# A change to a kernel

A Trainium2 kernel in raw Bass. Each change is traced through the code before it is run; then its result is given, and at the end why.

## The inputs

From the reference program:

~~~python
kernel_name = 'mk_prb_d2_jaxref_r4_4f7185'
~~~

The reference program's inputs, by name, type and shape:

~~~text
L0_attn_x: float32 [16, 512, 256]
L0_attn_Wq: float32 [1024, 256]
L0_attn_Wk: float32 [1024, 256]
L0_attn_Wv: float32 [1024, 256]
L0_attn_Wa: float32 [1024, 256]
L0_attn_ba: float32 [1024]
L0_attn_Wb: float32 [16, 256]
L0_attn_bb: float32 [16]
L0_attn_Wg: float32 [1024, 256]
L0_attn_Wo: float32 [256, 1024]
L0_attn_qcw: float32 [1024, 1, 4]
L0_attn_qcb: float32 [1024]
L0_attn_kcw: float32 [1024, 1, 4]
L0_attn_kcb: float32 [1024]
L0_attn_vcw: float32 [1024, 1, 4]
L0_attn_vcb: float32 [1024]
L0_attn_ln_w: float32 [64]
L0_attn_ln_b: float32 [64]
L0_ffn_W_base: float32 [256, 256]
L0_ffn_b_base: float32 [256]
L0_ffn_gate_W: float32 [10, 256]
L0_ffn_gate_b: float32 [10]
L0_ffn_lora_down: float32 [10, 4, 256]
L0_ffn_lora_up: float32 [10, 256, 4]
L1_attn_w_qkv: float32 [256, 768]
L1_attn_b_qkv: float32 [768]
L1_attn_w_out: float32 [256, 256]
L1_attn_b_out: float32 [256]
L1_ffn_kernel: float32 [256, 256]
L1_ffn_bias: float32 [256]
L1_ffn_a: float32 [256, 16]
L1_ffn_b: float32 [16, 256]
~~~

## The kernel

This version passes the check below. Parts that the changes do not touch are left out, as marked.

~~~python
import numpy as np
import concourse.bass as bass
from concourse import mybir
from contextlib import ExitStack
B, T, HID = 16, 512, 256
H, DK, DV, TAPS = 16, 64, 64, 4
HD = H * DV
C = 16
GB = 8
GROUPS = B // GB
P = GB * C
STEPS = (T // C) * GROUPS
HP = H // 2
MT = 3 * HD // 128
ROW = DV + C
SLOT = DV + 2 * C
E, R = 10, 4
ER = E * R
EPS = 1e-5
F_BANKS = 2
F_START, F_USES, F2_USES = 14, 12, 4
def front1_use(s):
    return 4 * s if isinstance(s, int) and s < 2 else F_START + F_USES * (s - 2)
def cross_use(s):
# ... lines 25 to 36 stand in the diff
Y_BANKS = 3
STATE_AFTER_TAPS = (9, 12, 14, 16)
HALF, TAIL = C // 2, 3
HALF_START, HALF_END = (3, 4), (1, 2)
def token_ops(k):
    w = HALF - 1 - k
    return 1 + (0 if w == 0 else 1 + (w if w <= TAIL else 2))
TOKENS_OPS = sum(token_ops(k) for k in range(HALF))
FIRST_HALF_OPS = HALF_START[0] + TOKENS_OPS + HALF_END[0]
SOLVE_OPS = FIRST_HALF_OPS + HALF_START[1] + TOKENS_OPS + HALF_END[1]
def solved(r):
    return (FIRST_HALF_OPS if r >= HALF else 0) + HALF_START[r // HALF] + sum(map(token_ops, range(r % HALF))) + 1
DECAY_OPS, EB_OPS, ROWS_OPS = HALF + 1, HALF + 2, HALF + 4
def accumulated(r):
    return ROWS_OPS + (1 if r >= HALF else 0) + 3 * (r + 1)
POOL_OPS = accumulated(C - 1)
RSQRT_STEPS = 3
NORM_OPS = 6 + 2 * RSQRT_STEPS
H1, D1 = 16, 16
NT = T // 128
PARTS = 3
PAIRS = [(q, k) for q in range(PARTS) for k in range(PARTS - q)]
ROWS = D1 * len(PAIRS)
QK_TILES = 2 * H1 // 8
RSQRT_MAGIC = float(0x5F3759DF)
ROUND = 1.5 * 2.0 ** 23
f32 = mybir.dt.float32
bf16 = mybir.dt.bfloat16
i32 = mybir.dt.int32
u32 = mybir.dt.uint32
ALU = mybir.AluOpType
ACT = mybir.ActivationFunctionType
AX = mybir.AxisListType
def due(value):
    return not isinstance(value, int) or value > 0
def state_part(u):
    return 2 * (u // 4) + u % 2, u // 2 % 2
def held(engine, passed):
    engine.sem_inc(passed, 1)
def rsqrt_ops(nc, y, v, t, link):
    link(nc.vector.tensor_scalar(t.bitcast(i32), v.bitcast(i32), 1, None, ALU.logical_shift_right))
    link(nc.vector.tensor_scalar(y.bitcast(i32), t.bitcast(i32), -1.0, RSQRT_MAGIC, ALU.mult, ALU.add))
    for _ in range(3):
        link(nc.vector.tensor_tensor(t, y, y, ALU.mult))
        link(nc.vector.tensor_tensor(t, t, v, ALU.mult))
        link(nc.vector.tensor_scalar(t, t, -0.5, 1.5, ALU.mult, ALU.add))
        link(nc.vector.tensor_tensor(y, y, t, ALU.mult))
def dma_of(sems, n, g, ahead, each=16):
    return sems[(g + ahead) % GROUPS], each * (n + (g + ahead) // GROUPS + 1)
def slot_loop(nc, engine, slot, first, last, loop):
    for s in range(first, loop[0]):
        slot(s, (s - s % 2) // 2, s % 2, s, s)
    with nc.Fori(0, (loop[1] - loop[0] + 1) // 2, engines=[engine.engine], hint_back_edge=True) as i:
        for g in range(2):
            slot(2 * i + (loop[0] + g), i + loop[0] // 2, g, loop[0], loop[1])
    for s in range(loop[1] + 1, last + 1):
        slot(s, (s - s % 2) // 2, s % 2, s, s)
def layer0_recurrence(nc, ins, o_dram):
    def dram(name, shape):
        return nc.dram_tensor(name, shape, f32).ap()
    prod_dram = [dram(f"prod_dram{g}", [GB * 4, P, ROW]) for g in range(GROUPS)]
    v_dram = [dram(f"v_dram{g}", [C, GB, H, DV]) for g in range(GROUPS)]
    a_dram = [dram(f"a_dram{g}", [C, GB, H, DV]) for g in range(GROUPS)]
    beta_dram = [dram(f"beta_dram{g}", [GB, H, C]) for g in range(GROUPS)]
    upd_dram = [dram(f"upd_dram{g}", [GB, H, C, DV]) for g in range(GROUPS)]
    e_dram = [dram(f"e_dram{g}", [GB, H, HALF, DV]) for g in range(GROUPS)]
    x_dram = [dram(f"x_dram{g}", [C, GB, H, DV]) for g in range(GROUPS)]
    decay_dram = [dram(f"decay_dram{g}", [2, GB * HP, DV]) for g in range(GROUPS)]
    x = ins["L0_attn_x"]
    with ExitStack() as ctx:
        def sb(name, shape, dt=f32):
            return ctx.enter_context(nc.sbuf_tensor(name, shape, dt))
        def ps(name, shape):
# ... lines 110 to 145 left out
        xk = sb("xk", [128, C, DV])
        sc = sb("sc", [128, 2, HP, 2 * C])
# ... lines 148 to 167 left out
        f_filled, f_freed = sem("f_filled"), sem("f_freed")
# ... lines 169 to 175 left out
        e_wr, xe_in, x_wr, xk_in = ([sem(f"{name}{g}") for g in range(GROUPS)] for name in ("e_wr", "xe_in", "x_wr", "xk_in"))
        a_wr, beta_wr, v_wr, p_wr, qp_in, kp_in, vb_in, ab_in, nb_in, upd_wr, xd_in, dec_wr, db_in, o_wr = (
            [sem(f"{name}{g}") for g in range(GROUPS)] for name in
            ("a_wr", "beta_wr", "v_wr", "p_wr", "qp_in", "kp_in", "vb_in", "ab_in", "nb_in", "upd_wr", "xd_in",
             "dec_wr", "db_in", "o_wr"))
        solve_chain, pool_chain = sem("solve_chain"), sem("pool_chain")
        decayed = sem("decayed")
        sp_passed, pool_passed, pe_passed, dve_passed = map(sem, ("sp_passed", "pool_passed", "pe_passed", "dve_passed"))
        FIRST, LOOP, LAST = -4, (4, STEPS - 5), STEPS
        block = ctx.enter_context(nc.Block())
        def valid(lo, hi):
            return 0 <= lo and hi < STEPS
        def updates(lo, hi):
            return 0 <= lo and hi < STEPS - GROUPS
        @block.sync
        def _(sp):
            for tile, src in (
                (wqkv[:], ins["wqkv"].rearrange("(k p) n -> p k n", p=128)),
                (wa[:], ins["wa"].rearrange("(k p) n -> p k n", p=128)),
                (wbeta[:], ins["wbeta"].rearrange("(k p) n -> p k n", p=128)),
                (ba[:], ins["L0_attn_ba"].rearrange("(a n) -> a n", a=1)),
                (bb[:], ins["L0_attn_bb"].rearrange("(n a) -> n a", a=1)),
                (conv_w[:], ins["conv_w"]),
                (conv_b[:], ins["conv_b"]),
            ):
                sp.dma_start(tile, src).then_inc(consts_in, 16)
            def load_x(n, g):
                src = x[GB * g:GB * g + GB].rearrange("b (n t) c -> n b t c", t=C)
                sp.dma_start(xt[:], src[bass.ds(n, 1)]).then_inc(x_in[g], 16)
            def slot(s, n, g, lo, hi):
                o = 1 - g
                if updates(lo - 1, hi - 1):
                    t = s - 1
                    sp.wait_ge(*dma_of(upd_wr, n, g, -1))
                    held(sp, sp_passed)
                    if due(8 * t):
                        sp.wait_ge(d_filled, 8 * t)
                        held(sp, sp_passed)
                    for b in range(GB):
                        sp.dma_start(xd[C * b:C * b + C, :, b % 2, :],
                                     upd_dram[o][b].rearrange("h t i -> t h i")).then_inc(xd_in[o], 16)
                if valid(lo - 1, hi - 1):
                    sp.wait_ge(pool_chain, POOL_OPS * s)
                    held(sp, sp_passed)
                    dst = o_dram.rearrange("(n t) b h i -> n t b h i", t=C)[:, :, GB * o:GB * o + GB]
                    sp.dma_start(dst[bass.ds(n - 1 + g, 1)].rearrange("o t b h i -> (o b h) t i"), qp[:, o, :, 0:DV]).then_inc(o_wr[o], 16)
                if valid(lo + 1, hi + 1):
                    if due(SOLVE_OPS * s):
                        sp.wait_ge(solve_chain, SOLVE_OPS * s)
                        held(sp, sp_passed)
                    sp.wait_ge(*dma_of(a_wr, n, g, 1))
                    held(sp, sp_passed)
                    sp.dma_start(ab[:, o], a_dram[o].rearrange("t b h i -> (b h) t i")).then_inc(ab_in[o], 16)
                    sp.wait_ge(*dma_of(beta_wr, n, g, 1))
                    held(sp, sp_passed)
                    sp.dma_start(nb[:, o], beta_dram[o].rearrange("b h t -> (b h) t")).then_inc(nb_in[o], 16)
                if updates(lo, hi):
                    sp.wait_ge(pool_chain, POOL_OPS * s + DECAY_OPS)
                    held(sp, sp_passed)
                    if due(dma_of(db_in, n, g, -2, 32)[1]):
                        sp.wait_ge(*dma_of(db_in, n, g, -2, 32))
                        held(sp, sp_passed)
                    sp.dma_start(decay_dram[g].rearrange("two m i -> m two i"), acb[:]).then_inc(dec_wr[g], 16)
                if valid(lo, hi):
                    sp.wait_ge(solve_chain, SOLVE_OPS * s + FIRST_HALF_OPS)
                    held(sp, sp_passed)
                    if due(dma_of(xe_in, n, g, -2, 16 * GB)[1]):
                        sp.wait_ge(*dma_of(xe_in, n, g, -2, 16 * GB))
                        held(sp, sp_passed)
                    sp.dma_start(e_dram[g].rearrange("b h t i -> (b h) t i"), eb[:, 0:HALF]).then_inc(e_wr[g], 16)
                    sp.wait_ge(*dma_of(v_wr, n, g, 0))
                    held(sp, sp_passed)
                    sp.wait_ge(*dma_of(e_wr, n, g, 0))
                    held(sp, sp_passed)
# ... lines 250 to 255 stand in the diff
                    if due(s):
                        sp.wait_ge(decayed, s)
                        held(sp, sp_passed)
# ... lines 259 to 268 stand in the diff
                    held(sp, sp_passed)
                    load_x(n + 2, g)
                if valid(lo + 1, hi + 1):
                    src = prod_dram[o].rearrange("m (h k r) c -> (m h) k r c", h=4, k=2)
                    sp.wait_ge(*dma_of(p_wr, n, g, 1))
                    held(sp, sp_passed)
                    if due(SOLVE_OPS * s):
                        sp.wait_ge(solve_chain, SOLVE_OPS * s + solved(HALF))
                        held(sp, sp_passed)
                    elif valid(lo, hi):
                        sp.wait_ge(solve_chain, solved(HALF))
                        held(sp, sp_passed)
                    sp.dma_start(kp[:], src[:, 0]).then_inc(kp_in[o], 16)
                if updates(lo, hi):
                    sp.wait_ge(solve_chain, SOLVE_OPS * (s + 1))
                    held(sp, sp_passed)
                    if due(dma_of(xd_in, n, g, -2, 16 * GB)[1]):
                        sp.wait_ge(*dma_of(xd_in, n, g, -2, 16 * GB))
                        held(sp, sp_passed)
                    sp.dma_start(upd_dram[g].rearrange("b h t i -> (b h) (t i)"), eb[:]).then_inc(upd_wr[g], 16)
                if valid(lo + 1, hi + 1):
                    sp.wait_ge(*dma_of(v_wr, n, g, 1))
                    held(sp, sp_passed)
                    sp.dma_start(vb[:, o], v_dram[o].rearrange("t b h i -> (b h) t i")).then_inc(vb_in[o], 16)
                    if due(dma_of(o_wr, n, g, -1)[1]):
                        sp.wait_ge(*dma_of(o_wr, n, g, -1))
                        held(sp, sp_passed)
                    sp.dma_start(qp[:, o], src[:, 1]).then_inc(qp_in[o], 16)
                if lo == LAST:
                    for g in range(GROUPS):
                        sp.wait_ge(o_wr[g], 16 * STEPS // GROUPS)
            slot_loop(nc, sp, slot, FIRST, LAST, LOOP)
        @block.gpsimd
        def _(pool):
            nc.gpsimd.memset(ident[:], 0.0).then_inc(ident_done, 1)
            pool.wait_ge(ident_done, 1)
            nc.gpsimd.affine_select(out=ident[:], in_=ident[:], compare_op=ALU.not_equal, fill=1.0, base=0,
                                    pattern=[[-1, 128]], channel_multiplier=1).then_inc(ident_done, 1)
            pool.wait_ge(init_done, 1)
            def scale_values(s, n, g):
                pool.wait_ge(*dma_of(nb_in, n, g, 0))
                pool.wait_ge(*dma_of(vb_in, n, g, 0))
                held(pool, pool_passed)
                nc.gpsimd.tensor_tensor(vb[:, g], vb[:, g], nb[:, g].unsqueeze(2).to_broadcast([128, C, DV]),
                                        ALU.mult).then_inc(values_scaled, 1)
            def slot(s, n, g, lo, hi):
                if valid(lo, hi):
                    outputs(s, n, g, lo, hi)
                if valid(lo + 1, hi + 1):
                    scale_values(s + 1, n + g, 1 - g)
            def outputs(s, n, g, lo, hi):
                base, made = POOL_OPS * s, [0]
                def link(ins, back=0):
                    made[0] += 1
                    ins.then_inc(pool_chain, 1)
                    pool.wait_ge(pool_chain, base + made[0] - back)
                pool.wait_ge(*dma_of(ab_in, n, g, 0))
                if updates(lo - 1, hi - 1):
                    pool.wait_ge(*dma_of(upd_wr, n, g, -1))
                if due(SOLVE_OPS * s):
                    pool.wait_ge(solve_chain, SOLVE_OPS * s)
                held(pool, pool_passed)
                ebs = eb[:].rearrange("p (h t) i -> p h t i", h=2)
                abs_ = ab[:, g].rearrange("p (h t) i -> p h t i", h=2)
                link(nc.gpsimd.tensor_copy(ebs[:, :, HALF - 2], abs_[:, :, HALF - 1]))
                for r in range(HALF - 3, -1, -1):
                    link(nc.gpsimd.tensor_tensor(ebs[:, :, r], ebs[:, :, r + 1], abs_[:, :, r + 1], ALU.mult))
                link(nc.gpsimd.tensor_tensor(acs[:], ebs[:, :, 0], abs_[:, :, 0], ALU.mult))
                if updates(lo - 1, hi - 1):
                    pool.wait_ge(*dma_of(dec_wr, n, g, -1))
                link(nc.gpsimd.tensor_tensor(acb[:], acs[:, 0], acs[:, 1], ALU.mult))
                held(pool, pool_passed)
                link(nc.gpsimd.memset(ebs[:, :, HALF - 1], 1.0))
# ... lines 342 to 348 left out
                for r in range(C):
                    if r == HALF:
                        pool.wait_ge(*dma_of(xk_in, n, g, 0))
                        rest = qp[:, g, HALF:C, 0:DV]
                        held(pool, pool_passed)
                        link(nc.gpsimd.tensor_tensor(rest, rest, xk[:, HALF:C], ALU.add))
# ... lines 355 to 365 left out
        def _(pe):
# ... lines 367 to 369 left out
            def use(first, k):
                if due(first + k - F_BANKS + 1):
                    pe.wait_ge(f_freed, first + k - F_BANKS + 1)
                return f_bank[k % F_BANKS]
            def update(s, n, g, pairs):
                if pairs[0] == 0:
                    pe.wait_ge(f_freed, front2_use(s) + 2)
                    pe.wait_ge(*dma_of(xd_in, n, g, 0, 16 * GB))
                for p in pairs:
                    if due(8 * s + 2 * p):
                        pe.wait_ge(d_freed, 8 * s + 2 * p)
                    held(pe, pe_passed)
                    last = [None, None]
                    for k in range(4):
                        for par in range(2):
                            for e in range(2):
                                q, hh = state_part(2 * p + e)
                                h = 2 * (4 * hh + k) + par
                                last[e] = nc.tensor.matmul(d_bank[e][64 * par:64 * par + 64, 128 * k:128 * k + 128],
                                                           kt[32 * q:32 * q + 32, g, DK * h:DK * h + DK],
                                                           xd[32 * q:32 * q + 32, h, :, :], start=True, stop=True)
                    for mm in last:
                        mm.then_inc(d_filled, 1)
            def front2(s, n, g):
                for j in range(4):
                    bank = use(front2_use(s), j)
                    pe.wait_ge(silu_done, CONV_BANKS * s + j + 3)
                    for i in range(4):
                        mm = nc.tensor.transpose(bank[:, 128 * i:128 * i + 128], z[:, 4 * j + i, :], ident[:])
                    mm.then_inc(f_filled, 1)
            def products(s, n, g):
                if due(8 * (s - 1)):
                    pe.wait_ge(d_freed, 8 * (s - 1))
                pe.wait_ge(silu_done, CONV_BANKS * s + 5)
                for b in range(GB):
                    if due(8 * s + b - 1):
                        pe.wait_ge(p_freed, 8 * s + b - 1)
                    held(pe, pe_passed)
                    for hq in range(4):
                        for hpo in range(2):
                            for par in range(2):
                                at_ = 32 * (2 * hpo + par)
                                slot_ = st[g][64 * par:64 * par + 64, b, 2 * hq + hpo, :]
                                mm = nc.tensor.matmul(p_bank[b % 2][at_:at_ + 32, ROW * hq:ROW * hq + ROW],
                                                      slot_[:, DV:DV + 2 * C], slot_[:, 0:ROW], start=True, stop=True)
                    mm.then_inc(p_filled, 1)
            def transposed(s, g):
                bank = use(front1_use(s), 0)
                pe.wait_ge(xn_ready, s + 1)
                for k in range(2):
                    mm = nc.tensor.transpose(bank[:, 128 * k:128 * k + 128], xn[:, 128 * k:128 * k + 128], ident[:])
                mm.then_inc(f_filled, 1)
                pe.wait_ge(f_freed, front1_use(s) + 1)
            def gate(s, g, j):
                bank = use(front1_use(s), 1 + j)
                for k in range(2):
                    nc.tensor.matmul(bank[:], xnT[:, g, k, :], wa[:, k, 512 * j:512 * j + 512], start=k == 0, stop=False)
                nc.tensor.matmul(bank[:], ones[:], ba[:, 512 * j:512 * j + 512], start=False, stop=True).then_inc(f_filled, 1)
            def betas(s, g):
                bank = use(front1_use(s), 3)
                for k in range(2):
                    mm = nc.tensor.matmul(bank[0:H, 0:P], wbeta[:, k, :], xnT[:, g, k, :], start=k == 0, stop=k == 1)
                mm.then_inc(f_filled, 1)
            def scores(s, g):
                pe.wait_ge(keys_placed, s + 1)
                banks = [use(scores_use(s), par) for par in range(2)]
                held(pe, pe_passed)
                for hp in range(HP):
                    for par in range(2):
                        for q in range(4):
                            later = st[g][64 * par:64 * par + 64, 2 * q:2 * q + 2, hp, DV:DV + 2 * C]
                            mm = nc.tensor.matmul(banks[par][32 * q:32 * q + 32, 2 * C * hp:2 * C * hp + 2 * C],
                                                  z[64 * par:64 * par + 64, hp, 2 * C * q:2 * C * q + 2 * C],
                                                  later.rearrange("p b (k u t) -> p u b k t", k=2, u=2)[:, 1],
                                                  start=True, stop=True)
                        if hp == HP - 1:
# ... lines 446 to 451 stand in the diff
                    for k in range(HP):
                        h = HP * u + k
                        for q in range(4):
                            mm = nc.tensor.matmul(bank[32 * q:32 * q + 32, DV * k:DV * k + DV],
                                                  sc[32 * q:32 * q + 32, h % 2, h // 2, :],
                                                  xe[32 * q:32 * q + 32, DV * h:DV * h + DV], start=True, stop=True)
                    mm.then_inc(f_filled, 1)
            def project(s, g, j):
                if j < 2:
                    if due(8 * s):
                        pe.wait_ge(p_freed, 8 * s)
                elif j == 2:
                    if due(CONV_BANKS * s):
                        pe.wait_ge(silu_done, CONV_BANKS * s)
                else:
                    pe.wait_ge(silu_done, CONV_BANKS * s + j - 2)
                held(pe, pe_passed)
                bank = conv_bank(j)
                for i in range(4):
                    m = 4 * j + i
                    for k in range(2):
                        mm = nc.tensor.matmul(bank[:, 128 * i:128 * i + 128], wqkv[:, k, 128 * m:128 * m + 128],
                                              xnT[:, g, k, :], start=k == 0, stop=k == 1)
                mm.then_inc(c_filled, 1)
            def slot(s, n, g, lo, hi):
                front, ahead, state = valid(lo + 1, hi + 1), valid(lo + 2, hi + 2), updates(lo - 1, hi - 1)
                before = s - 1, n - 1 + g, 1 - g
                if front:
                    project(s + 1, 1 - g, 2)
                if ahead:
                    transposed(s + 2, g)
                    gate(s + 2, g, 0)
                if front:
                    project(s + 1, 1 - g, 3)
                if ahead:
                    gate(s + 2, g, 1)
                if front:
                    project(s + 1, 1 - g, 4)
                if state:
                    update(*before, (0,))
                if front:
                    project(s + 1, 1 - g, 5)
                if ahead:
                    betas(s + 2, g)
                if state:
                    update(*before, (1,))
                if valid(lo, hi):
                    cross(s, n, g)
                if state:
# ... lines 501 to 511 stand in the diff
            act.wait_ge(consts_in, 16 * 7)
            act.wait_ge(init_done, 1)
            def filled(first, k):
                act.wait_ge(f_filled, first + k + 1)
                return f_bank[k % F_BANKS]
            def evict(s, g, j):
                act.wait_ge(c_filled, CONV_BANKS * s + j + 1)
                bank = conv_bank(j)
                now = bank.rearrange("p (m b t) -> p m b t", m=4, b=GB)
                rows = y[:, j % Y_BANKS]
                nc.scalar.activation(rows[:, :, :, 0:TAPS - 1], halo[:, g, 4 * j:4 * j + 4], ACT.Copy).then_inc(halo_done, 1)
                act.wait_ge(halo_done, CONV_BANKS * s + j + 1)
                nc.scalar.activation(halo[:, g, 4 * j:4 * j + 4], now[:, :, :, C - TAPS + 1:], ACT.Copy)
                nc.scalar.activation(rows[:, :, :, TAPS - 1:], now, ACT.Copy).then_inc(y_copied, 1)
                act.wait_ge(y_copied, CONV_BANKS * s + j + 1)
                for i in range(4):
                    m = 4 * j + i
                    last = nc.scalar.activation(bank[:, 128 * i:128 * i + 128], bank[:, 128 * i:128 * i + 128], ACT.Identity,
                                                bias=conv_b[:, m:m + 1], scale=conv_w[:, m, TAPS - 1:TAPS])
                last.then_inc(z_started, 1)
            def silu(s, g, j):
                act.wait_ge(conv_chain, CONV_OPS * s + CONV_OPS // CONV_BANKS * (j + 1))
# ... lines 534 to 540 stand in the diff
                                         bank.rearrange("p (h b t) -> p b h t", h=4, b=GB), ACT.Silu).then_inc(silu_done, 1)
                else:
                    nc.scalar.activation(z[:, 4 * j - 8:4 * j - 4, :], bank.rearrange("p (h t) -> p h t", h=4),
                                         ACT.Silu).then_inc(silu_done, 1)
            def place_keys(s, g):
                act.wait_ge(silu_done, CONV_BANKS * s + 4)
                if due(8 * (s - 1)):
                    act.wait_ge(p_filled, 8 * (s - 1))
                nc.scalar.activation(st[g][:, :, :, DV:DV + C], z[:, 0:HP, :].rearrange("p h (b t) -> p b h t", b=GB),
                                     ACT.Copy, scale=float(DK) ** -0.5).then_inc(keys_placed, 1)
            def front2(s, n, g):
                if due(8 * (s - 1)):
                    act.wait_ge(d_filled, 8 * (s - 1))
                if due(dma_of(v_wr, n, g, -1)[1]):
                    act.wait_ge(*dma_of(v_wr, n, g, -1))
                for j in range(4):
                    bank = filled(front2_use(s), j)
                    dst = kt[:, g] if j < 2 else vt
                    nc.scalar.activation(dst[:, 512 * (j % 2):512 * (j % 2) + 512], bank[:], ACT.Copy,
                                         scale=float(DK) ** -0.5 if j < 2 else 1.0).then_inc(f_freed, 1)
                act.wait_ge(f_freed, front2_use(s) + F2_USES)
                if due(dma_of(vb_in, n, g, -2)[1]):
                    act.wait_ge(*dma_of(vb_in, n, g, -2))
                act.dma_start(v_dram[g].rearrange("t b h i -> b t (h i)"), vt[:]).then_inc(v_wr[g], 16)
            def masked_scores(s, g):
                for par in range(2):
                    bank = filled(scores_use(s), par)
                    at_ = bank[:, 0:2 * C * HP].rearrange("p (h c) -> p h c", h=HP)
                    for b in range(2):
                        last = nc.scalar.activation(sc[:, par, :, C * b:C * b + C], at_[:, :, C * b:C * b + C], ACT.Copy,
                                                    scale=batch_mask[:, b:b + 1])
                    last.then_inc(f_freed, 1)
            def crossed(s, n, g):
                act.wait_ge(*dma_of(p_wr, n, g, 0))
                if due(dma_of(x_wr, n, g, -1)[1]):
                    act.wait_ge(*dma_of(x_wr, n, g, -1))
                for u in range(2):
                    bank = filled(cross_use(s), u)
                    nc.scalar.activation(xo[:, 512 * u:512 * u + 512], bank[:], ACT.Copy).then_inc(f_freed, 1)
                act.wait_ge(f_freed, cross_use(s) + 2)
                if due(dma_of(xk_in, n, g, -2)[1]):
                    act.wait_ge(*dma_of(xk_in, n, g, -2))
                act.dma_start(x_dram[g].rearrange("t b h i -> b t (h i)"), xo).then_inc(x_wr[g], 16)
            def products(s, n, g):
                if due(dma_of(x_wr, n, g, -1)[1]):
                    act.wait_ge(*dma_of(p_wr, n, g, -1))
                    act.wait_ge(*dma_of(x_wr, n, g, -1))
                for b in range(GB):
                    act.wait_ge(p_filled, 8 * s + b + 1)
                    nc.scalar.activation(prod[:, b, :], p_bank[b % 2][:, 0:4 * ROW], ACT.Copy).then_inc(p_freed, 1)
                act.wait_ge(p_freed, 8 * s + 8)
                if due(dma_of(qp_in, n, g, -2)[1]):
                    act.wait_ge(*dma_of(qp_in, n, g, -2))
                if due(dma_of(kp_in, n, g, -2)[1]):
                    act.wait_ge(*dma_of(kp_in, n, g, -2))
                act.dma_start(prod_dram[g].rearrange("m p c -> p m c"), prod[:].rearrange("p b (q c) -> p (b q) c", c=ROW)).then_inc(p_wr[g], 16)
            def transposed(s, g):
                bank = filled(front1_use(s), 0)
                nc.scalar.activation(xnT[:, g].rearrange("p k t -> p (k t)"), bank[:, 0:2 * P], ACT.Copy).then_inc(f_freed, 1)
            def gates(s, n, g):
                if due(dma_of(a_wr, n, g, -1)[1]):
                    act.wait_ge(*dma_of(a_wr, n, g, -1))
                for j in range(2):
                    bank = filled(front1_use(s), 1 + j)
                    nc.scalar.activation(at[:, 512 * j:512 * j + 512], bank[:], ACT.Sigmoid).then_inc(f_freed, 1)
                act.wait_ge(f_freed, front1_use(s) + 3)
                if due(dma_of(ab_in, n, g, -2)[1]):
                    act.wait_ge(*dma_of(ab_in, n, g, -2))
                act.dma_start(a_dram[g].rearrange("t b h i -> b t (h i)"), at[:]).then_inc(a_wr[g], 16)
            def betas(s, n, g):
                bank = filled(front1_use(s), 3)
                if due(dma_of(beta_wr, n, g, -1)[1]):
                    act.wait_ge(*dma_of(beta_wr, n, g, -1))
                nc.scalar.activation(bt[:], bank[0:H, 0:P], ACT.Sigmoid, bias=bb[:]).then_inc(f_freed, 1)
                act.wait_ge(f_freed, front1_use(s) + 4)
                nc.scalar.activation(bt[:], bt[:], ACT.Copy, scale=-1.0).then_inc(bneg_done, 1)
                act.wait_ge(bneg_done, s + 1)
                if due(dma_of(nb_in, n, g, -2)[1]):
                    act.wait_ge(*dma_of(nb_in, n, g, -2))
                act.dma_start(beta_dram[g].rearrange("b h t -> h b t"), bt[:].rearrange("h (b t) -> h b t", b=GB)).then_inc(beta_wr[g], 16)
            def slot(s, n, g, lo, hi):
                front, ahead, state = valid(lo + 1, hi + 1), valid(lo + 2, hi + 2), updates(lo - 1, hi - 1)
                if front:
                    evict(s + 1, 1 - g, 2)
# ... lines 625 to 636 stand in the diff
                if valid(lo, hi):
# ... lines 638 to 650 stand in the diff
            for g in range(2):
                nc.vector.memset(st[g][:, :, :, 0:DV], 0.0)
            nc.vector.memset(xd[:], 0.0)
            nc.vector.memset(vt[:], 0.0)
            dve.wait_ge(ident_done, 2)
            own = ident[:].rearrange("p (q b u r) -> p b u q r", q=4, b=2, u=2)
            nc.vector.tensor_reduce(batch_mask[:], own[:, :, 0], AX.XY, ALU.add).then_inc(norm_chain, 1)
            dve.wait_ge(norm_chain, 1)
            nc.vector.tensor_scalar(batch_mask[:], batch_mask[:], float(DK) ** -0.5, None, ALU.mult)
            nc.vector.memset(ones[:], 1.0)
            nc.vector.memset(halo[:], 0.0).then_inc(init_done, 1)
            dve.wait_ge(consts_in, 16 * 7)
            dve.wait_ge(init_done, 1)
            def conv(s, k):
                j, tap = k // (TAPS - 1), k % (TAPS - 1)
                if tap == 0:
                    dve.wait_ge(z_started, CONV_BANKS * s + j + 1)
                for i in range(4):
                    m = 4 * j + i
                    if tap:
                        dve.wait_ge(conv_chain, CONV_OPS * s + 4 * k + i - 3)
                    zz = conv_bank(j)[:, 128 * i:128 * i + 128].rearrange("p (b t) -> p b t", b=GB)
                    nc.vector.scalar_tensor_tensor(
                        out=zz, in0=y[:, j % Y_BANKS, i, :, tap:tap + C], scalar=conv_w[:, m, tap:tap + 1], in1=zz,
                        op0=ALU.mult, op1=ALU.add).then_inc(conv_chain, 1)
            def decay(s, n, g):
                dve.wait_ge(*dma_of(db_in, n, g, 0, 32))
                dve.wait_ge(p_filled, 8 * (s + 1))
                sv = st[g][:, :, :, 0:DV]
                nc.vector.tensor_tensor(sv.rearrange("p b h i -> p (b h) i"), sv.rearrange("p b h i -> p (b h) i"), db[:],
                                        ALU.mult).then_inc(decayed, 1)
            def state(s, g, u):
                q, hh = state_part(u)
                if u == 0:
                    dve.wait_ge(decayed, s + 1)
                dve.wait_ge(d_filled, 8 * s + u + 1)
                part = st[g][:, 2 * q:2 * q + 2, 4 * hh:4 * hh + 4, 0:DV]
                nc.vector.tensor_tensor(part, d_bank[u % 2][:].rearrange("p (h b i) -> p b h i", h=4, b=2), part,
                                        ALU.add).then_inc(d_freed, 1)
            def norm(s, n, g, meanwhile):
                base, made = NORM_OPS * s + 1, [0]
                def link(ins):
                    made[0] += 1
                    ins.then_inc(norm_chain, 1)
                    meanwhile()
                    dve.wait_ge(norm_chain, base + made[0])
                dve.wait_ge(x_in[g], 16 * (n + 1))
                link(nc.vector.bn_stats(bst[:], xt[:]))
                held(dve, dve_passed)
                link(nc.vector.bn_aggr(mv[:], bst[:]))
                link(nc.vector.tensor_scalar(var[:], mv[:, 1:2], EPS, None, ALU.add))
                link(nc.vector.tensor_scalar(mhalf[:], mv[:, 1:2], EPS, -0.5, ALU.add, ALU.mult))
                link(nc.vector.tensor_scalar(rstmp[:].bitcast(i32), var[:].bitcast(i32), 1, None, ALU.logical_shift_right))
                link(nc.vector.tensor_scalar(rs[:].bitcast(i32), rstmp[:].bitcast(i32), -1.0, RSQRT_MAGIC, ALU.mult, ALU.add))
                for _ in range(RSQRT_STEPS):
                    link(nc.vector.tensor_scalar(rstmp[:], rs[:], rs[:], mhalf[:], ALU.mult, ALU.mult))
                    link(nc.vector.tensor_scalar(rs[:], rstmp[:], 1.5, rs[:], ALU.add, ALU.mult))
                if due(s):
                    dve.wait_ge(f_filled, front1_use(s - 1) + 1)
                nc.vector.tensor_scalar(xn[:], xt[:], mv[:, 0:1], rs[:], ALU.subtract, ALU.mult).then_inc(xn_ready, 1)
            def half(s, n, g, later):
                base, made = SOLVE_OPS * s + FIRST_HALF_OPS * later, [0]
                t0 = HALF * later
                def link(ins, back=0):
                    made[0] += 1
                    ins.then_inc(solve_chain, 1)
                    dve.wait_ge(solve_chain, base + made[0] - back)
                if later:
                    dve.wait_ge(*dma_of(xk_in, n, g, 0))
                    dve.wait_ge(pool_chain, POOL_OPS * s + ROWS_OPS)
                    link(nc.vector.tensor_tensor(kp[:, t0, 0:DV], kp[:, t0, 0:DV], xk[:, 0], ALU.add), 1)
                    link(nc.vector.tensor_tensor(rows_bank[:, 1:HALF], kp[:, t0 + 1:C, 0:DV], xk[:, 1:HALF], ALU.add), 1)
                else:
# ... lines 724 to 762 left out
            def slot(s, n, g, lo, hi):
                update, front, now = updates(lo - 1, hi - 1), valid(lo + 1, hi + 1), valid(lo, hi)
                if front:
# ... lines 766 to 772 left out
                def between_halves():
                    k = next(groups, None)
                    if k is not None and front:
# ... lines 776 to 779 left out
                if valid(lo + 3, hi + 3):
# ... lines 781 to 829 left out
        self.before = [0] * WORK_BANKS if not attention else [first[k] + full[k] * b for k in range(WORK_BANKS)]
# ... lines 831 to 840 left out
def layer0_end_and_layer1(nc, ins, o_dram, out):
    x = ins["L0_attn_x"]
    part_dram = [nc.dram_tensor(f"part_dram{m}", [PARTS, D1, 8, T], bf16).ap() for m in range(QK_TILES)]
    with ExitStack() as ctx:
# ... lines 845 to 948 left out
        sp_passed, pe_passed, dve_passed = map(sem, ("sp_passed2", "pe_passed2", "dve_passed2"))
# ... lines 950 to 959 left out
        def _(sp):
# ... lines 961 to 981 left out
            def write_parts(m, done):
                sp.wait_ge(parts_ready, done + m + 1)
                held(sp, sp_passed)
                for c in range(PARTS):
                    sp.dma_start(part_dram[m][c].rearrange("d h t -> h d t"), parts[:, m, c, :]).then_inc(part_wr[m], 16)
            def read_stack(m, b):
                sp.wait_ge(part_wr[m], 16 * PARTS * (b + 2))
                held(sp, sp_passed)
# ... lines 990 to 999 left out
            def body(b, turn, attention, tiles_, more):
                def load(bt, j):
                    if due(NT * bt + j - 1):
                        sp.wait_ge(xn2_chain, x1_stats(bt, j - 2))
                    held(sp, sp_passed)
# ... lines 1005 to 1045 left out
        def _(pe):
# ... lines 1047 to 1056 left out
            def body(b, turn, attention, tiles_, more):
# ... lines 1058 to 1067 left out
                def scores(j, which):
                    for n in which:
                        t, h = n // 4, 4 * j + n % 4
                        bank, filled = place("score", j, n)
                        if due(freed_before("score", j, n)[1]):
                            pe.wait_ge(*freed_before("score", j, n))
                        nc.tensor.matmul(bank[:], qs[0:ROWS, h, 128 * t:128 * t + 128], ks[0:ROWS, h, :],
                                         start=True, stop=True).then_inc(filled, 1)
# ... lines 1076 to 1165 left out
                if attention:
# ... lines 1167 to 1170 left out
                    scores(0, range(4 * NT))
                    maxima(0)
                for j in range(NT):
# ... lines 1174 to 1179 left out
                    for half in range(HALVES):
                        if attention:
# ... lines 1182 to 1184 left out
                            if j + 1 < NT:
                                scores(j + 1, scores_in(half))
# ... lines 1187 to 1343 left out
        def _(dve):
# ... lines 1345 to 1385 left out
            def body(b, turn, attention, tiles_, more):
# ... lines 1387 to 1396 left out
                def scores(j, which):
                    for n in which:
                        bank, freed = place("score", j, n)
                        dve.wait_ge(*filled("score", j, n))
                        nc.vector.tensor_reduce(nmax[:, n:n + 1], bank[:], AX.X, ALU.max, negate=True).then_inc(freed, 1)
# ... lines 1402 to 1498 left out
                if attention:
                    for use in PROJECTIONS:
                        project(*use)
                    scores(0, range(4 * NT))
# ... lines 1503 to 1506 left out
                for j in range(NT):
                    if attention and j:
                        join(j - 1)
                    for half in range(HALVES):
                        if attention and j + 1 < NT:
                            scores(j + 1, scores_in(half))
# ... lines 1513 to 1595 left out
~~~

## The check

Each version is built for the chip and then run in the instruction-level simulator with its race detector on. The run must end, and the outputs must be finite and agree with the reference within bounds. A version can fail by a data race, a semaphore race, a deadlock, NaN or inf, wrong values, a read of memory that it has not written, or a refusal by the build. The simulator fills memory that was never written with NaN and refuses most reads of bytes that still belong to an earlier tile.

## Change 1, to the kernel above

~~~diff
--- before.py
+++ after.py
@@ -25,12 +25,12 @@
     if isinstance(s, int) and s >= STEPS - 2:
         return F_START + F_USES * (STEPS - 2) + (8 if s == STEPS - 1 else 0)
     return F_START + F_USES * s + 4
-def scores_use(s):
+def front2_use(s):
     if isinstance(s, int) and s == 0:
         return 8
     return F_START + F_USES * (s - 1) + (2 if isinstance(s, int) and s == STEPS - 1 else 6)
-def front2_use(s):
-    return scores_use(s) + 2
+def scores_use(s):
+    return front2_use(s) + F2_USES
 CONV_BANKS = MT // 4
 CONV_OPS = MT * (TAPS - 1)
 TAP_GROUPS = CONV_BANKS * (TAPS - 1)
@@ -250,6 +250,10 @@
                     for b in range(GB):
                         sp.dma_start(xe[C * b:C * b + HALF].rearrange("t (h i) -> t h i", h=H),
                                      e_dram[g][b].rearrange("h t i -> t h i")).then_inc(xe_in[g], 16)
+                if valid(lo, hi):
+                    sp.wait_ge(*dma_of(x_wr, n, g, 0))
+                    held(sp, sp_passed)
+                    sp.dma_start(xk[:], x_dram[g].rearrange("t b h i -> (b h) t i")).then_inc(xk_in[g], 16)
                 if updates(lo, hi):
                     sp.wait_ge(*dma_of(dec_wr, n, g, 0))
                     held(sp, sp_passed)
@@ -259,10 +263,6 @@
                     for par in range(2):
                         rows = decay_dram[g][par:par + 1].to_broadcast([64, GB * HP, DV])
                         sp.dma_start(db[64 * par:64 * par + 64], rows).then_inc(db_in[g], 16)
-                if valid(lo, hi):
-                    sp.wait_ge(*dma_of(x_wr, n, g, 0))
-                    held(sp, sp_passed)
-                    sp.dma_start(xk[:], x_dram[g].rearrange("t b h i -> (b h) t i")).then_inc(xk_in[g], 16)
                 if valid(lo + 4, hi + 4):
                     if due(s + 4):
                         sp.wait_ge(xn_ready, s + 4)
@@ -446,6 +446,7 @@
                             mm.then_inc(f_filled, 1)
             def cross(s, n, g):
                 pe.wait_ge(*dma_of(xe_in, n, g, 0, 16 * GB))
+                pe.wait_ge(f_freed, scores_use(s) + 2)
                 for u in range(2):
                     bank = use(cross_use(s), u)
                     held(pe, pe_passed)
@@ -501,11 +502,12 @@
                     update(*before, (2, 3))
                 if front:
                     products(s + 1, n + g, 1 - g)
-                    scores(s + 1, 1 - g)
                     front2(s + 1, n + g, 1 - g)
                 if ahead:
                     for j in range(2):
                         project(s + 2, g, j)
+                if front:
+                    scores(s + 1, 1 - g)
             slot_loop(nc, pe, slot, FIRST, LAST, LOOP)
         @block.scalar
         def _(act):
@@ -534,7 +536,7 @@
                 if j == 0 and due(8 * (s - 1)):
                     act.wait_ge(p_filled, 8 * (s - 1))
                 if j == 2 and due(s):
-                    act.wait_ge(f_filled, front2_use(s - 1) + F2_USES)
+                    act.wait_ge(f_filled, scores_use(s - 1) + 2)
                 bank = conv_bank(j)
                 if j < 2:
                     nc.scalar.activation(st[g][:, :, 4 * j:4 * j + 4, DV + C:DV + 2 * C],
@@ -625,12 +627,15 @@
                 if ahead:
                     transposed(s + 2, g)
                 if front:
-                    for j in range(3, CONV_BANKS):
-                        silu(s + 1, 1 - g, j - 3)
-                        evict(s + 1, 1 - g, j)
+                    for j in range(3):
+                        silu(s + 1, 1 - g, j)
+                        if j < 2:
+                            evict(s + 1, 1 - g, j + 3)
                 if ahead:
                     gates(s + 2, n + 1, g)
                     betas(s + 2, n + 1, g)
+                if front:
+                    evict(s + 1, 1 - g, 5)
                 if front:
                     silu(s + 1, 1 - g, 3)
                     place_keys(s + 1, 1 - g)
@@ -638,13 +643,14 @@
                     crossed(s, n, g)
                 if front:
                     silu(s + 1, 1 - g, 4)
+                    silu(s + 1, 1 - g, 5)
                     products(s + 1, n + g, 1 - g)
-                    silu(s + 1, 1 - g, 5)
-                    masked_scores(s + 1, 1 - g)
                     front2(s + 1, n + g, 1 - g)
                 if ahead:
                     for j in range(2):
                         evict(s + 2, g, j)
+                if front:
+                    masked_scores(s + 1, 1 - g)
             slot_loop(nc, act, slot, FIRST, LAST, LOOP)
         @block.vector
         def _(dve):
~~~

### Trace

1. Hunks in order.
- `scores_use`/`front2_use`: numbering of the two `f_bank` banks; front2 takes its four uses first, scores its two after.
- SP: the `xk` load (`x_wr`, `xk_in`) moves ahead of the `db` load (`dec_wr`, `decayed`, `db_in`).
- PE `cross`: new wait on `f_freed`.
- PE slot: `scores(s+1)` moves behind `front2(s+1)` and `project(s+2, 0/1)`.
- ACT `silu`: the guard on `z` becomes `scores_use(s-1)+2`.
- ACT slot: `evict(5)` goes behind gates and betas, `silu(5)` before products, `masked_scores` to the end.

2. Numbering. Slot -2 issues front1(0), uses 0..3. Slot -1 issues front1(1) at 4..7, front2(0) at 8..11 and scores(0) at 12..13. `F_START` = 14 follows. In slot s: front1(s+2) at 14+12s, cross(s) at 18+12s, front2(s+1) at 20+12s, scores(s+1) at 24+12s..25+12s; the next slot starts at 26+12s. In slot STEPS-2 there is no front1, so with base B = 14+12(STEPS-2): cross at B, front2(STEPS-1) at B+2..B+5, scores at B+6..B+7. Then cross(STEPS-1) at B+8, which is the `8 if s == STEPS - 1`. Every first number is even, so `k % F_BANKS` agrees with the count parity. The numbers are gapless.

3. Do PE and ACT walk the uses in one order? PE: transposed, gate 0, gate 1, betas, cross, front2, scores. ACT: transposed, gates, betas, crossed, front2, masked_scores. The orders match, and `use` waits for `first + k - 1` frees, so each bank is refilled only after its previous use was freed.

4. `sc`: cross(s) reads what masked_scores(s) wrote at the end of ACT slot s-1. In a middle slot `use(cross_use(s), 0)` already waits for 17+12s frees. In the last slot it waits only for B+7, one short of the second score bank. The added `pe.wait_ge(f_freed, scores_use(s) + 2)` gives B+2+4+2 = B+8. At s = 0 it is 14, reached in slot -1. For overwriting, masked_scores(s+1) follows crossed(s), which waited for both cross fills. That buffer is ordered both ways.

5. `z`: the late scores still read `z[.., hp, ..]` for hp 0..7, written by silu 2 and 3. Can the next silu 2 overtake it? `silu(s, j=2)` waits `f_filled >= scores_use(s-1)+2`, the very last PE use of that step, which also covers front2's transposes. For s = 1: 14, produced in PE slot -1. Silus 3 to 5 follow on the strict FIFO, and their writes come after that wait. For reading, scores waits `keys_placed`, and PE has already passed `silu_done` of 6s+6 in front2.

6. `st[g]`: scores(s) reads columns DV to DV+2C. Their next writers are silu(s+2, 0/1) and place_keys(s+2), guarded visibly by `p_filled`, which no longer trails scores. However, ACT consumed scores(s) in masked_scores(s) through `filled`, in slot s-1; silu(s+2, 0) runs in slot s+1. Hence the read is complete. Products reads the placed keys: it waits `silu_done` of 6s+5, silu 4, and `place_keys` stays before silu 4 on ACT. DVE decay and state write only 0:DV, disjoint columns.

7. Evictions. `y[:, j % 3]`: evict 5 reuses slot 2, whose conv finished before silu 2 passed, and silu 2 still precedes it. Evict 3 follows silu 0, evict 4 follows silu 1, and evict(s+2, 0/1) follow silu 3 and 4. The order of `z_started`, `halo_done` and `silu_done` increments is still 0..5, so the counts keep their meaning.

8. Does evict 5 behind betas close a cycle? ACT betas needs PE betas, which stands behind gate 1, project 4, update(0) and project 5. Project 5 waits `silu_done` 6(s+1)+3: silu 2, before gates on ACT. PE betas' `use(…, 3)` waits for gate 0 to be freed, done in gates. Update(0) needs `xd_in` of s-1, loaded at the start of SP's slot, and frees of earlier state. Gates and betas wait for `ab_in` and `nb_in` of step s, issued in SP slot s-1. Nothing there asks for conv 5.

9. Silu 5 before products: it needs conv 5 on DVE, hence evict 5, which precedes it. Could DVE be stuck first on something from ACT products(s+1)? The later half needs `xk_in`(s), fed by crossed(s), before silu 5. State(s-1) needs `d_filled` from updates (2, 3), which PE issues before products. Decay(s-1) needs products(s-1) and `db_in`(s-1), both from earlier slots. `kp`(s+1) is read in the next slot. The printed waits form no loop; the DVE slot body is left out.

10. PE project(s+2, 0/1) before scores: it waits `p_freed` 8(s+2), all of ACT products(s+1), which stands before ACT front2. ACT then evicts both and reaches masked_scores. PE scores waits for front2 frees, already issued on ACT. No mutual wait.

11. SP: `xk` before `db`. Overwriting `xk` needs the readers of step s-1 finished. Slot s has waited `pool_chain` POOL_OPS*s and `solve_chain` SOLVE_OPS*s + FIRST_HALF_OPS, so both readers are done without `decayed`. Now `db`(s) waits behind `x_wr`(s). Does crossed(s) need `db_in`(s)? It needs update(s-1, 1), hence `d_freed` from state(s-1), hence decay(s-1), hence `db_in`(s-1), one slot back. The DVE slot computes `update = updates(lo - 1, hi - 1)`, consistent with decay of s-1 there, though its call is in left-out lines. The `db` load keeps its `dec_wr` and `decayed` waits.

12. `xe` and `vt`: SP waits `v_wr`(s) before loading `xe`, which suggests shared bytes. If shared, ACT front2(s+1) writes after crossed(s) saw cross filled, and the next `xe` load waits for `v_wr`(s+1). The cross-before-front2 order is kept. `xo` and `prod` keep their `p_wr`/`x_wr` waits.

13. PSUM: the scores and front2 banks pass between PE and ACT by `f_filled`/`f_freed` attached to the producing instructions; the Trainium skill's PSUM page asks for guarding by bank, and this is by whole bank. `start=True` groups for scores are single matmuls, so clearing bits loses no sum. No new operand shape appears.

14. Weighing: no fault follows from the printed lines. The riskiest new access is the last cross reading `sc`, closed by the added `f_freed` wait at B+8; the leftover risk is a cycle through the unseen DVE slot order. The forecast is a pass.

Verdict before the run: it passes the check (chance of passing: 87 in 100).

### Result

The version passed the check. It also gave the right result on a Trainium2 chip.

## Why change 1 passed

A near version failed with a data race:

~~~text
RaceCondition: Single-core race (core 0)
READ(sc) without proper synchronization with prior op WRITE(sc) which is Activation instruction #4924, but this READ is only synchronized with Activation instructions through #4923.
Prior Instruction I-8804 : ACT Activation wait:S[f_filled]>=766 out=[dt.float32@sc_set+256:[[512, 128], [32, 8], [1, 16]]] in=[dt.float32@f_bank1_set:[[512, 128], [32, 8], [1, 16]], 0, dt.float32@batch_mask_set:[[2, 128], [1, 1]], 0] func=ActivationFunctionType.Copy 
[cut]
~~~

From that version to this one:

~~~diff
--- before.py
+++ after.py
@@ -447,4 +447,5 @@
             def cross(s, n, g):
                 pe.wait_ge(*dma_of(xe_in, n, g, 0, 16 * GB))
+                pe.wait_ge(f_freed, scores_use(s) + 2)
                 for u in range(2):
                     bank = use(cross_use(s), u)
~~~

The weakest place is the read of `sc` by `cross` in the last slot. `masked_scores` now ends the ACT slot, so its second half, `par` 1, may still be running when PE enters `cross(63)`.

STEPS is 64, so `scores_use(63)` is 764 and its two banks are free at `f_freed` 766. `cross_use(63)` is also 766, and `use(…, 0)` waits only for 766 - 1 = 765. The added `pe.wait_ge(f_freed, scores_use(s) + 2)` asks for 766.

The near version lacks only that line. Its message names the missing step: the unsynchronized write waits for `f_filled` 766, reads `f_bank1` and writes `sc` at element 256, which is `par` 1. The PE read was ordered only through the instruction before it.

In middle slots `use` waits for 17+12s where 14+12s is needed. In slot 62 it waits for 757 where 758 is needed. There `project(63, 3)`, earlier on PE, waits for `silu(63, 0)`, which ACT issues after `masked_scores(62)`, and ScalarE is strict FIFO. Slot 63 has no `project`.

The deciding rule comes from the code's counts and the message: the reader must be ordered after the last write of `sc`, for instance by a wait for the free count that this write increments, or by an earlier wait on a later ScalarE instruction, as `silu_done` gives in slot 62.

The trace in hindsight. The forecast was right. Step 4 decided it, with B+7 against B+8, or 765 against 766. It leaves out slot 62, where `use` is also one short and the `silu_done` wait in `project` covers the read. Step 6 is false in "guarded visibly by `p_filled`, which no longer trails scores": on PE, products stood before scores in the old slot too, so `p_filled` never trailed them. The closing reason given there, `masked_scores(s)` having consumed the scores, still holds. Step 12 guessed from the `v_wr` wait that `xe` and `vt` may share bytes, and steps 9 and 11 leaned on the left-out DVE slot order. The pass settles in the simulator the doubt about a cycle there; the run on the chip also gave the right result.

To carry over. When a producer moves to the end of its slot and its consumer relied on a ring-buffer wait that is one short of the last free, recount that wait in the final slots, where the uses and other waits in between drop out.
